# A change to a kernel

A Trainium2 kernel in raw Bass. Each change is traced through the code before it is run; then its result is given, and at the end why.

## The inputs

The reference program's inputs, by name, type and shape:

~~~text
L0_attn_a_x: float32 [2, 1024, 128]
L0_attn_a_Wq: float32 [128, 128]
L0_attn_a_Wk: float32 [128, 128]
L0_attn_a_Wv: float32 [128, 128]
L0_attn_a_Wo: float32 [128, 128]
L0_attn_b_fwd_a_logit: float32 [128]
L0_attn_b_fwd_Wx: float32 [128, 128]
L0_attn_b_fwd_bx: float32 [128]
L0_attn_b_fwd_Wgx: float32 [128, 128]
L0_attn_b_fwd_bgx: float32 [128]
L0_attn_b_fwd_Wga: float32 [128, 128]
L0_attn_b_fwd_bga: float32 [128]
L0_attn_b_fwd_Wo: float32 [128, 128]
L0_attn_b_fwd_bo: float32 [128]
L0_attn_b_bwd_a_logit: float32 [128]
L0_attn_b_bwd_Wx: float32 [128, 128]
L0_attn_b_bwd_bx: float32 [128]
L0_attn_b_bwd_Wgx: float32 [128, 128]
L0_attn_b_bwd_bgx: float32 [128]
L0_attn_b_bwd_Wga: float32 [128, 128]
L0_attn_b_bwd_bga: float32 [128]
L0_attn_b_bwd_Wo: float32 [128, 128]
L0_attn_b_bwd_bo: float32 [128]
L0_attn_b_ld_W: float32 [128, 128]
L0_attn_b_ld_b: float32 [128]
L0_ffn_weight: float32 [128, 128]
L0_ffn_alpha: float32 [1]
L0_ffn_bias: float32 [128]
L1_attn_a_Wq: float32 [128, 128]
L1_attn_a_Wk: float32 [128, 128]
L1_attn_a_Wv: float32 [128, 128]
L1_attn_a_Wo: float32 [128, 128]
L1_attn_a_bo: float32 [128]
L1_attn_b_W_query: float32 [16, 128, 8]
L1_attn_b_W_key: float32 [16, 128, 8]
L1_attn_b_W_val: float32 [16, 128, 8]
L1_attn_b_W_out: float32 [16, 8, 128]
L1_ffn_Wg: float32 [128, 8]
L1_ffn_We: float32 [128, 128]
L1_ffn_be: float32 [128]
~~~

## The kernel

This version passes the check below. Parts that the changes do not touch are left out, as marked.

~~~python
from contextlib import ExitStack
import numpy as np
import concourse.bass as bass
from concourse import mybir
ALU = mybir.AluOpType
ACT = mybir.ActivationFunctionType
AX = mybir.AxisListType
F32 = mybir.dt.float32
BF16 = mybir.dt.bfloat16
F16 = mybir.dt.float16
P = 128
B, S = 2, 1024
N = B * S
NC = N // 512
NT = N // P
H, D = 16, 8
# ... lines 17 to 20 left out
QT = P - 1 - 2 * HALF
WT = -(-S // QT)
QW = WT * QT
KW = WT * P
PADW = HALF + QW + HALF + 3
E = 8
CAP = N // E
NEG = -1.0e30
UNITS = B * H
KT = S // P
PAIRS = H // 2
KR = 48
# ... lines 33 to 37 left out
RUN_CHUNKS = ((0, 1), (2, 3), (0, 1), (2,), (3,))
# ... lines 39 to 51 left out
def build(nc, xT, weights, biases, wg, out, stages=8):
    with ExitStack() as ctx:
        def sb(name, shape, dt=F32):
            return ctx.enter_context(nc.sbuf_tensor(name, shape, dt))
        def sem(name):
            return ctx.enter_context(nc.semaphore(name))
        qw_dram = nc.dram_tensor("qw_dram", (KR, H, B * QW), BF16).ap()
        kw_dram = nc.dram_tensor("kw_dram", (KR + 2, H, B * KW), BF16).ap()
        mw_dram = nc.dram_tensor("mw_dram", (UNITS, 32, P), BF16).ap()
        ow_dram = nc.dram_tensor("ow_dram", (B, H, 32, 4 * OW), F32).ap()
        qf_dram = nc.dram_tensor("qf_dram", (KR, H, N), BF16).ap()
        kf_dram = nc.dram_tensor("kf_dram", (KR + 2, H, N), BF16).ap()
        m_dram = nc.dram_tensor("m_dram", (ALL_SLOTS // 2, 32, P), BF16).ap()
        o_dram = nc.dram_tensor("o_dram", (8, H, 32, 4, P), F32).ap()
        bank = [ctx.enter_context(nc.psum_tensor(f"bank{i}", [P, 512], F32)) for i in range(2)]
        wide = ctx.enter_context(nc.psum_tensor("wide", [P, 6, 512], F32))
# ... lines 68 to 71 left out
        xc, sq = xcsq[:, 0:N], xcsq[:, N:2 * N]
        xp = sb("xp", [P, B, PADW])
# ... lines 74 to 76 left out
        ident = sb("ident", [P, P])
# ... lines 78 to 102 left out
        scr = sb("scr", [P, B * KW + 3 * (KW + QW) // 2 + 1])
# ... lines 104 to 113 left out
        of = big[:, 6 * N:6 * N + 512].rearrange("p (n c) -> p n c", n=4)
# ... lines 115 to 125 left out
        onesb = sb("onesb", [P, 2 * H * B * KW // P], BF16)
        sel = sb("sel", [4 * H, 4, P])
# ... lines 128 to 135 left out
        o0 = sb("o0", [H, B, H, D + 1])
        o0s = sb("o0s", [H, B, D + 1])
        z0 = sb("z0", [H, B, H, D])
        q0x = sb("q0x", [H, B, 3])
        q0o = sb("q0o", [P, B])
        rg = big[:, 0:3 * N].rearrange("p (n t) -> p n t", n=3)
# ... lines 142 to 147 stand in the diff
        mw = sb("mw", [P, NT, E])
        moh = sb("moh", [P, NT * E])
        mloc = sb("mloc", [P, NT, E])
        mt1 = sb("mt1", [P, E, NT])
        mt2 = sb("mt2", [P, E, NT])
        mst = sb("mst", [P, 6, NT])
        mgate = sb("mgate", [P, NT])
        power = mst[:, 2, :]
        x_loaded, w_loaded = sem("x_loaded"), sem("w_loaded")
        c_steps = sem("c_steps")
# ... lines 158 to 185 left out
        mx_ready, mx_read = sem("mx_ready"), sem("mx_read")
# ... lines 187 to 189 left out
        pv_done, pv_evac = sem("pv_done"), sem("pv_evac")
# ... lines 191 to 196 left out
        g0a = sem("g0a")
        at_out, o_mm = sem("at_out"), sem("o_mm")
        f_mm = sem("f_mm")
        r_gelu, r_u_mm, r_u = sem("r_gelu"), sem("r_u_mm"), sem("r_u")
        r_gate_mm, r_gate, r_bias = sem("r_gate_mm"), sem("r_gate"), sem("r_bias")
# ... lines 202 to 208 stand in the diff
        def w(name):
            return W[:, WI[name], :]
        def bcol(name):
            return bias[:, BI[name]:BI[name] + 1]
        def xch(t, c):
# ... lines 214 to 216 left out
        def xn(c):
            b, o = c // 2, HALF + 512 * (c % 2)
            return xp[:, b, o:o + 512]
        def xnt(t):
            b, o = t // KT, HALF + P * (t % KT)
            return xp[:, b, o:o + P]
        QCH = ((0, 5), (5, 5), (10, 1))
        def chunks():
            for b in range(B):
                for t, n in QCH:
                    yield "q", b, xp[:, b, HALF + t * QT:HALF + (t + n) * QT], n * QT, t * QT
# ... lines 228 to 234 left out
        CBUF = 3
# ... lines 236 to 245 left out
        def place(i):
            blk, h = i % SLOTS // H, i % H
            return blk // 2, blk % 2, h // 2, 64 * (h % 2), h
        nst = min(stages, 8)
        MEANS = {0: 0}
# ... lines 251 to 260 stand in the diff
        START = (4 * 35, 4 * 67, 4 * 99, 4 * 115, 4 * ALL_SLOTS)
        LAST = RUNS - 1
        END = START[LAST] + TICK["add"] + 1
        FILL = {"sel": 26, "wo": 3, "mean1": 3, "var1": 6, "norm1": 4, "logits": 3, "gate": 8}
        STORE, LOAD = 17, (21, 23, 25, 27)
        def steps_at(tick):
            for r in range(RUNS):
                for name in TICK:
                    if name == "we1" and len(RUN_CHUNKS[r]) == 1:
                        continue
                    if tick - START[r] == TICK[name] and (r < 2 or TICK[name] <= TICK["add"]):
# ... lines 272 to 276 left out
        for tick in range(END):
            i, c = tick // 4, tick % 4
            if i < ALL_SLOTS:
                for t in (2 * c, 2 * c + 1):
                    s_index[i, t] = len(s_index)
            if i + AHEAD < ALL_SLOTS:
                m_index[i + AHEAD, c] = len(m_index)
            for r, name in steps_at(tick):
                if name in M_STEPS:
# ... lines 286 to 293 stand in the diff
            return sum(len(RUN_CHUNKS[a]) for a in range(r))
        block = ctx.enter_context(nc.Block())
        @block.sync
        def _(sp):
            for c in range(NC):
                sp.dma_start(xch(x, c), xT[:, 512 * c:512 * c + 512]).then_inc(x_loaded, 16)
# ... lines 300 to 304 left out
            for dram in (kw_dram, kf_dram):
                cols = dram.shape[2] * H * 2 // P
                sp.dma_start(dram[KR:KR + 2, :, :].rearrange("r h c -> (r h c)").rearrange("(p c) -> p c", c=cols),
                             onesb[:, 0:cols]).then_inc(ones_out, 16)
# ... lines 309 to 311 left out
            def windowed_attention():
# ... lines 313 to 328 left out
                def shift(u):
                    b, p, r, h = place_w(u)
                    sp.wait_ge(nm_out[u % 4], 16 * (u // 4 + 1))
                    rows = mw_dram[u, 0:2 * WT, 0:QT].rearrange("(a y) q -> a y q", a=2)
                    sp.dma_start(qopw[r + KR:r + KR + 2, p, QW * b:QW * b + QW].rearrange("a (y q) -> a y q", q=QT),
                                 rows).then_inc(nm_in[u % 8], 16)
                def heads_out(u):
                    b, p, r, h = place_w(u)
                    sp.wait_ge(pv_evac, u + 1)
                    sp.dma_start(ow_dram[b, h, :, :].rearrange("r (c q) -> c r q", c=4),
                                 ow[:, u % 4, :]).then_inc(o_out[u % 4], 16)
                def batch_in(b):
                    for j in range(4):
                        sp.wait_ge(o_out[j], 16 * H * (b + 1) // 4)
                    sp.dma_start(denw[:, b, :], ow_dram[b, :, D, 0:S].rearrange("h (g q) -> h g q", g=8)).then_inc(w_den, 16)
                    sp.dma_start(aT[:, S * b:S * b + S], ow_dram[b, :, 0:D, 0:S]).then_inc(w_in, 16)
# ... lines 345 to 380 left out
            def load_full(b, k, odd, p0, p1, group):
                dst, src, rows = (qop, qf_dram, KR) if k else (kop, kf_dram, KR + 2)
                r = 64 * odd
                sp.dma_start(dst[r:r + rows, p0:p1, S * b:S * b + S],
                             src[:, 2 * p0 + odd:2 * p1:2, S * b:S * b + S]).then_inc(op_in[group], 16)
            def full_attentions():
# ... lines 387 to 391 left out
                def shift(i):
# ... lines 393 to 395 left out
                    at, o = S * b + 512 * y, 8 * (i % 2)
# ... lines 397 to 402 left out
                def heads_out(i):
                    s = UNITS + i
                    sp.wait_ge(pv_evac, s + 1)
                    sp.dma_start(o_dram[i // H, i % H, :, :, :].rearrange("r c q -> c r q"), of[:, s % 4, :]).then_inc(o_out[s % 4], 16)
                def block_in(blk):
                    for j in range(4):
                        sp.wait_ge(o_out[j], 16 * (UNITS + H * (blk + 1)) // 4)
                    sp.dma_start(denf[:, blk % 4, :], o_dram[blk, :, D, :, :].rearrange("h c q -> c h q")).then_inc(o_den, 16)
                    at = 512 * (blk % 4)
                    sp.dma_start(aT[:, at:at + 512], o_dram[blk, :, 0:D, :, :].rearrange("h r c q -> h r (c q)")).then_inc(o_in[blk % 4], 16)
# ... lines 413 to 465 left out
        def _(pool):
            n = [0]
            def step(ins):
                n[0] += 1
                ins.then_inc(c_steps, 1)
                pool.wait_ge(c_steps, n[0])
# ... lines 472 to 485 left out
            pool.memset(onesb[:, :], 1.0).then_inc(ones_rows, 1)
# ... lines 487 to 524 left out
            def split_shift(s, nm, rows, j, at):
                n = nm.shape[1]
                first, second = nms[0:rows, j % 4, at:at + n], nms[0:rows, j % 4, at + n:at + 2 * n]
                if j >= 4:
                    pool.wait_ge(nm_turned, j - 3)
                pool.tensor_copy(first, nm).then_inc(nm_first, 1)
                pool.wait_ge(nm_first, s + 1)
                pool.tensor_tensor(second, nm, first, ALU.subtract).then_inc(nm_split, 1)
            def add_means(t):
                pool.wait_ge(mt_evac, t + 1)
                pool.tensor_tensor(mrow[:, :], mrow[:, :], mtmp[:, :], ALU.add).then_inc(mt_add, 1)
            if nst > 0:
                for u in range(UNITS):
                    pool.wait_ge(wx_read, len(WG) * (u + 1))
                    split_shift(u, nmw[0:QT, u % 4, :], QT, u, 0)
            def recurrent():
                pool.wait_ge(xn_ready, NC * 3)
                for c in range(NC):
                    pool.tensor_tensor(xch(x, c), xch(x, c), xn(c), ALU.add).then_inc(r_sum, 1)
                for n in range(2 * NC):
                    pool.wait_ge(r_decay, n + 1)
                    a = rb[:, 1, 512 * n:512 * n + 512]
                    pool.tensor_tensor(rc[:, 512 * n:512 * n + 512], a, a, ALU.mult).then_inc(r_square, 1)
                for i, (d, c) in enumerate(ORDER):
                    if c >= 2:
                        n = NC * d + c
                        pool.wait_ge(r_in, n + 1)
# ... lines 552 to 561 stand in the diff
                    for c in RUN_CHUNKS[r]:
                        pool.tensor_tensor(xch(sq, c), xch(xc, c), xch(xc, c), ALU.mult).then_inc(c_square, 1)
# ... lines 564 to 570 stand in the diff
                        pool.tensor_tensor(xch(x, c), xch(x, c), xch(xc, c), ALU.add).then_inc(c_x, 1)
                if name[0:4] == "part":
                    k, j = int(name[5] == "q"), int(name[6])
                    m = 4 * r + 2 * k + j
                    pool.wait_ge(mx_read, m_index[r, name[5:7]] + 1)
                    o = partf[:, k, :, 512 * j:512 * j + 512]
                    pool.tensor_copy(o[:, 1, :], res[:, m % 3, :]).then_inc(c_second, 1)
                    pool.wait_ge(c_second, m + 1)
                    pool.tensor_tensor(o[:, 2, :], res[:, m % 3, :], o[:, 1, :], ALU.subtract).then_inc(c_third, 1)
            for n in range(ALL_SLOTS):
                pool.wait_ge(mx_read, m_index[n, 3] + 1)
                split_shift(UNITS + n, nmf[:, n % 4, :], P, UNITS + n // 2, 8 * (1 - n % 2))
# ... lines 583 to 590 left out
        def _(pe):
            def mm(o, l, r, start=True, stop=True, **kw):
                return nc.tensor.matmul(o, l, r, start=start, stop=stop, **kw)
# ... lines 594 to 599 left out
            def layernorm(k, tracked, after=None):
# ... lines 601 to 620 left out
                def spread(c):
                    pe.wait_ge(ln_rstd, NC * k + c + 1)
                    if c == 0:
                        pe.wait_ge(mt_evac, tracked + 1)
                    else:
                        pe.wait_ge(xn_ready, NC * k + c)
                    for g in range(4):
                        ins = mm(bk(g)[:, P * c:P * c + P], rowsel[32 * g:32 * g + 32, :],
                                 ln_rstd_s[32 * g:32 * g + 32, P * c:P * c + P])
                    ins.then_inc(ln_b, 1)
# ... lines 631 to 647 left out
            def ternary():
                pe.wait_ge(tw, 1)
                pe.wait_ge(pv_evac, 7)
                mm(bk(6)[:, 408:410], meanw[:, :], bias[:, BI["ld_b"]:BI["ld_b"] + 2]).then_inc(b_mean, 1)
                mm(bk(6)[:, 400:401], ones[:, :], ts_[:, 0:1]).then_inc(tw_sum, 1)
            def project_window():
# ... lines 654 to 656 left out
                for n, (kind, b, mov, cols, at) in enumerate(chunks()):
                    if n >= CBUF:
                        was, count = free[n - CBUF]
                        if was == "v":
                            pe.wait_ge(part_v, count)
                        else:
                            pe.wait_ge(residue, count)
# ... lines 664 to 676 left out
            def project_full(layer):
                done = []
                for n, (kind, c, m) in enumerate(halves(layer)):
                    if n >= CBUF:
                        was, count = done[n - CBUF]
                        if was == "v":
                            pe.wait_ge(fp_v, count)
                        else:
                            pe.wait_ge(fp_res, count)
# ... lines 686 to 729 left out
            def windowed_attention():
# ... lines 731 to 744 left out
                def maximum(u, g, y):
                    b, p, r, h = place_w(u)
                    t = WG[g][0]
                    q0, k0 = QW * b + QT * y, KW * b + P * y
# ... lines 749 to 762 left out
                def scores(u, g, y):
                    b, p, r, h = place_w(u)
                    t = WG[g][0]
                    q0, k0 = QW * b + QT * y, KW * b + P * y
# ... lines 767 to 770 left out
                def values(u):
# ... lines 772 to 782 left out
                    if u >= 2:
                        pe.wait_ge(pv_evac, u - 1)
# ... lines 785 to 806 left out
                for u in range(UNITS):
# ... lines 808 to 810 left out
                    if u % 6 == 3:
                        pe.wait_ge(pv_evac, u - 1)
# ... lines 813 to 834 left out
            def full_attentions():
# ... lines 836 to 838 left out
                def entry(n):
                    if n >= 2:
                        pe.wait_ge(mx_read, n - 1)
# ... lines 842 to 846 left out
                def maximum(i, c, half):
# ... lines 848 to 854 left out
                    q0 = S * b + 512 * y + P * c
                    k0 = S * b + 512 * half
# ... lines 857 to 859 left out
                def scores(i, t):
                    b, y, p, r, h = place(i)
                    if t == 0:
                        pe.wait_ge(nm_in[(UNITS + i) % 8], 16 * ((UNITS + i) // 8 + 1))
                    q0, k0 = S * b + 512 * y, S * b + P * t
                    mm(score_entry(s_index[i, t]), kop[r:r + KR + 2, p, k0:k0 + P],
                       qop[r:r + KR + 2, p, q0:q0 + 512]).then_inc(sc_ready, 1)
                def values(i, t):
# ... lines 868 to 870 left out
                    if t == 0:
                        pe.wait_ge(pv_evac, UNITS + i)
                    for c in range(4):
                        ins = mm(bk(7)[32 * c:32 * c + D + 1, 0:P], V[:, b * KT + t, h, :],
                                 ptf[:, n % PTS, P * c:P * c + P], start=(t == 0), stop=(t == KT - 1),
                                 skip_group_check=True)
# ... lines 877 to 882 stand in the diff
                def chain(r, name):
                    chunks, layer = RUN_CHUNKS[r], RUN_LAYER[r]
                    b, t0, tiles = chunks[0] // 2, 4 * chunks[0], 4 * len(chunks)
                    if name in M_STEPS:
                        k = entry(m_index[r, name])
                    if name == "sel":
                        fill(r, FILL["sel"])
                        for j, c in enumerate(chunks):
                            blk = 4 * (layer - 1) + c
                            pe.wait_ge(o_rden, blk + 1)
                            for g in range(4):
                                ins = mm(wide[:, k + j, P * g:P * g + P], sel[:, g, :], rdenf[:, blk % 4, :])
                    if name == "wo":
                        fill(r, FILL["wo"])
                        pe.wait_ge(mx_read, m_index[r, "sel"] + 1)
                        for j, c in enumerate(chunks):
                            ins = mm(wide[:, k + j, :], w("wo%d" % layer), xch(aT, c))
                    if name in ("mean1", "mean2"):
                        if name == "mean1":
                            fill(r, FILL["mean1"])
                            pe.wait_ge(mx_read, m_index[r, "wo"] + 1)
                        for j, c in enumerate(chunks):
                            if name == "mean2":
                                pe.wait_ge(c_x, summed(r) + j + 1)
                            ins = mm(wide[:, k + j, :], meanw[:, :], xch(x, c))
                    if name in ("var1", "var2"):
                        fill(r, FILL["var1"])
                        pe.wait_ge(c_square, squares(r, name) + len(chunks))
                        for g in range(4):
# ... lines 912 to 921 stand in the diff
                        for g in range(4):
                            ins = mm(wide[32 * g:32 * g + E, k, 0:32 * tiles], wgs[:, :],
                                     columns(xp[:, b, HALF:HALF + S], t0 % KT, tiles, g))
                    if name in ("we0", "we1"):
                        pe.wait_ge(mx_read, m_index[r, "norm1"] + 1)
                        mm(score_entry(s_index[r, name]), w("we"), xn(chunks[int(name[2])])).then_inc(sc_ready, 1)
                    if name == "count":
                        pe.wait_ge(c_onehot, r + 1)
                        hot = moh[:, E * t0:E * (t0 + tiles)]
                        mm(wide[:, k, 0:tiles * E], tri[:, :], hot)
# ... lines 932 to 941 stand in the diff
                    if name in ("v0", "v1"):
                        pe.wait_ge(mx_read, m_index[r, "norm2"] + 1)
                        o = score_entry(s_index[r, name])
                        for t in range(4):
                            ins = mm(o[:, P * t:P * t + P], xnt(t0 + 4 * int(name[1]) + t), w("wv2"))
# ... lines 947 to 955 left out
                for tick in range(END):
# ... lines 957 to 962 left out
                    if tick == 4 * ALL_SLOTS:
                        for t in range(KT - LAG, KT):
                            values(ALL_SLOTS - 1, t)
                        pe.wait_ge(pv_evac, UNITS + ALL_SLOTS)
# ... lines 967 to 971 left out
            def project_out_window():
                pe.wait_ge(wx_read, len(WG) * UNITS)
                pe.wait_ge(moe_const, 1)
                for c in range(NC):
                    pe.wait_ge(w_rden, c // 2 + 1)
                    if c == 3:
                        pe.wait_ge(ws_exp, len(WG) * UNITS)
# ... lines 979 to 981 left out
                pe.wait_ge(pv_evac, UNITS)
# ... lines 983 to 1057 left out
        def _(act):
# ... lines 1059 to 1091 left out
            def project_window():
                act.wait_ge(xn_ready, NC)
                for b in range(B):
                    act.copy(xwin[:, b, :, P - 1:P],
                             xp[:, b, HALF:HALF + 1].unsqueeze(1).broadcast_to((P, WT, 1))).then_inc(win_first, 1)
                def second(m, r, o):
# ... lines 1098 to 1124 left out
            def project_full(layer):
                def second(k, c, m):
# ... lines 1127 to 1156 left out
            def windowed_attention():
# ... lines 1158 to 1167 left out
                def values_out(u):
# ... lines 1169 to 1171 left out
                    fn(ow[:, u % 4, :], bk(6 + u % 2)[:, 0:OW], ACT.Copy).then_inc(pv_evac, 1)
# ... lines 1173 to 1178 left out
            def full_attentions():
# ... lines 1180 to 1191 left out
                def chain(r, name):
                    chunks = RUN_CHUNKS[r]
                    ts = slice(4 * chunks[0], 4 * chunks[-1] + 4)
# ... lines 1195 to 1214 left out
                    if name in ("v0", "v1"):
                        e, t0 = s_index[r, name], 4 * chunks[int(name[1])]
# ... lines 1217 to 1275 left out
        def _(dve):
            def tt(o, a, b, op):
                return nc.vector.tensor_tensor(o, a, b, op)
            def layernorm(k):
                def centre(c):
                    dve.wait_ge(ln_mean, NC * MEANS[k] + c + 1)
                    tt(xch(x, c), xch(x, c), bk(MEAN[c % 2]), ALU.subtract).then_inc(ln_cent, 1)
# ... lines 1283 to 1285 left out
                def normalise(c):
                    dve.wait_ge(ln_b, NC * k + c + 1)
                    tt(quarters(xn(c)), quarters(xch(x, c)), wide[:, 0:4, P * c:P * c + P], ALU.mult).then_inc(xn_ready, 1)
# ... lines 1289 to 1294 left out
            def centre_weights():
                for i, name in enumerate(CENTRED + ("tern",)):
# ... lines 1297 to 1299 left out
                    nc.vector.tensor_reduce(wsum[:, i:i + 1], v, AX.X, ALU.add).then_inc(w_sum, 1)
                dve.wait_ge(w_sum, 3)
                nc.vector.tensor_scalar(wmean[:, :], wsum[:, :], 1.0 / P, None, ALU.mult).then_inc(w_scaled, 1)
                dve.wait_ge(w_scaled, 1)
                for i, name in enumerate(CENTRED + ("tern",)):
                    v = tern[:, :] if name == "tern" else w(name)
                    nc.vector.tensor_scalar(v, v, wmean[:, i:i + 1], None, ALU.subtract).then_inc(w_centred, 1)
            def centre_biases():
# ... lines 1308 to 1312 left out
                tt(b, b, m, ALU.subtract).then_inc(b_centred, 1)
                dve.wait_ge(b_centred, 1)
                tt(bmean[:, :], bmean[:, :], bk(6)[:, 409:410], ALU.add).then_inc(b_sum, 1)
# ... lines 1316 to 1318 left out
            def ternary():
                dve.wait_ge(tw_sum, 1)
                nc.vector.tensor_scalar(ts_[:, 1:2], bk(6)[:, 400:401], 1.0 / (P * P), 0.7,
                                        ALU.mult, ALU.mult).then_inc(tw, 1)
                dve.wait_ge(tw, 2)
                nc.vector.tensor_scalar(ts_[:, 2:3], ts_[:, 1:2], -1.0, None, ALU.mult).then_inc(tw, 1)
                dve.wait_ge(tw, 3)
                nc.vector.tensor_scalar(tg[:, 0, :], w("tern"), ts_[:, 1:2], bcol("alpha"), ALU.is_gt, ALU.mult)
                nc.vector.tensor_scalar(tg[:, 1, :], w("tern"), ts_[:, 2:3], bcol("alpha"), ALU.is_lt,
                                        ALU.mult).then_inc(tw, 1)
                dve.wait_ge(tw, 4)
                tt(tern[:, :], tg[:, 0, :], tg[:, 1, :], ALU.subtract).then_inc(tw, 1)
            def project_window():
                def windows(b):
# ... lines 1333 to 1336 left out
                    nc.vector.tensor_copy(xwin[:, b, WT - 1, QT:P - 1], xp[:, b, QW:QW + over]).then_inc(win_ready, 1)
                dve.wait_ge(xn_ready, NC)
                windows(0)
                def third(m, r, o):
                    dve.wait_ge(part2, m + 1)
                    tt(o[:, 2, :], r, o[:, 1, :], ALU.subtract).then_inc(part3, 1)
                before = None
                m = 0
                for n, (kind, b, _, cols, at) in enumerate(chunks()):
                    if kind == "v" and b == 0 and at == 0:
                        windows(1)
                    if kind != "v":
# ... lines 1349 to 1352 left out
                        tt(r, bk(n % CBUF)[:, 0:cols], o[:, 0, :], ALU.subtract).then_inc(residue, 1)
# ... lines 1354 to 1359 left out
            def project_full(layer):
                def third(k, c, m):
                    dve.wait_ge(fp_second, m + 1)
                    o = partf[:, k, :, 512 * (c % 2):512 * (c % 2) + 512]
                    tt(o[:, 2, :], res[:, m % 3, :], o[:, 1, :], ALU.subtract).then_inc(fp_third, 1)
                before = None
                for n, (kind, c, m) in enumerate(halves(layer), 3 * NC * (layer - 1)):
                    if kind != "v":
# ... lines 1368 to 1371 left out
                        tt(res[:, m % 3, :], bk(4 + n % CBUF), partf[:, k, 0, 512 * (c % 2):512 * (c % 2) + 512],
                           ALU.subtract).then_inc(fp_res, 1)
# ... lines 1374 to 1382 left out
            def zero_maximum(b):
# ... lines 1384 to 1392 left out
                nc.vector.tensor_scalar(s0s[:, b, 1:2], s0s[:, b, 0:1], -SCALE, None, ALU.mult).then_inc(g0v, 1)
# ... lines 1394 to 1397 left out
            def zero_divide():
                dve.wait_ge(g0, 4)
                k = 6
                for b in range(B):
                    tt(o0[:, b, :, :], bk(7)[0:H, 160 * b:160 * b + H * (D + 1)].rearrange("p (h d) -> p h d", h=H),
                       hmaskT[:, :, :], ALU.mult).then_inc(g0v, 1)
                dve.wait_ge(g0v, 6)
                for b in range(B):
                    nc.vector.tensor_reduce(o0s[:, b, :], o0[:, b, :, :].rearrange("p h d -> p d h"), AX.X,
                                            ALU.add).then_inc(g0v, 1)
# ... lines 1408 to 1410 left out
                    nc.vector.tensor_scalar(o0s[:, b, 0:D], o0s[:, b, 0:D], s0s[:, b, 2:3], None,
                                            ALU.mult).then_inc(g0v, 1)
                    dve.wait_ge(g0v, k + 3)
                    tt(z0[:, b, :, :], hmaskT[:, :, 0:D], o0s[:, b, 0:D].unsqueeze(1).broadcast_to((H, H, D)),
                       ALU.mult).then_inc(g0v, 1)
                    k += 4
            def zero_out():
                dve.wait_ge(g0, 5)
                dve.wait_ge(pv_evac, 4)
                nc.vector.tensor_copy(q0o[:, :], bk(7)[:, 400:400 + B]).then_inc(g0v, 1)
            def turn(j, s):
# ... lines 1422 to 1461 left out
            def true_x():
                dve.wait_ge(mt_spread, 1)
                dve.wait_ge(b_sum, 1)
                for c in range(NC):
                    v = quarters(xch(x, c))
                    nc.vector.scalar_tensor_tensor(v, wide[:, 0:4, P * c:P * c + P], bmean[:, 0:1], v, ALU.add,
                                                   ALU.add).then_inc(x_out, 1)
            def full_attentions():
                count = [0]
                def d(ins):
                    count[0] += 1
                    ins.then_inc(c_dve, 1)
                    dve.wait_ge(c_dve, count[0])
                def maximum(i, c):
# ... lines 1476 to 1478 left out
                    nc.vector.tensor_reduce(nmf[:, i % 4, c:c + 1],
                                            wide[:, k:k + 2, :].rearrange("p g c -> p (g c)"), AX.X, ALU.max,
                                            negate=True).then_inc(mx_read, 1)
                def reciprocal(blk):
                    dve.wait_ge(o_den, 16 * (blk + 1))
                    v = denf[:, blk % 4, :]
                    if blk < 4:
                        d(nc.vector.tensor_scalar(v, v, DEN_EPS, None, ALU.add))
                    nc.vector.reciprocal(rdenf[:, blk % 4, :], v).then_inc(o_rden, 1)
                def chain(r, name):
                    chunks, layer = RUN_CHUNKS[r], RUN_LAYER[r]
                    b, t0, tiles = chunks[0] // 2, 4 * chunks[0], 4 * len(chunks)
                    span, ts = slice(P * t0, P * (t0 + tiles)), slice(t0, t0 + tiles)
                    if name in M_STEPS:
                        n = m_index[r, name]
# ... lines 1494 to 1499 stand in the diff
                        return mst[:, i, ts]
                    def wide8(t):
                        return t.unsqueeze(2).broadcast_to((P, tiles, E))
                    shifted, hot = me[:, ts, :], mw[:, ts, :]
                    onehot = moh[:, E * t0:E * (t0 + tiles)].rearrange("p (t e) -> p t e", e=E)
                    if name == "sel":
                        for c in chunks:
                            dve.wait_ge(o_in[c], 16 * layer)
                        tt(aT[:, span], aT[:, span], both, ALU.mult).then_inc(mx_read, 1)
                    if name == "wo":
                        if layer == 1:
                            nc.vector.scalar_tensor_tensor(x[:, span], both, bcol("bo"), x[:, span], ALU.add,
                                                           ALU.add).then_inc(mx_read, 1)
                        else:
                            tt(x[:, span], both, x[:, span], ALU.add).then_inc(mx_read, 1)
                    if name in ("mean1", "mean2"):
                        tt(xc[:, span], x[:, span], both, ALU.subtract).then_inc(mx_read, 1)
                    if name in ("var1", "var2"):
                        d(nc.vector.transpose(turned(tiles), wide[:, k, 0:32 * tiles]))
# ... lines 1519 to 1525 stand in the diff
                        d(nc.vector.tensor_reduce(small(0), logits, AX.X, ALU.max))
                        tt(shifted, logits, wide8(small(0)), ALU.subtract)
                        tt(hot, logits, wide8(small(0)), ALU.is_equal).then_inc(mx_read, 1)
                    if name == "onehot":
                        dve.wait_ge(mx_read, m_index[r, "logits"] + 1)
                        d(tt(hot, hot, rank[:, ts, :], ALU.mult))
                        d(nc.vector.tensor_reduce(small(4), hot, AX.X, ALU.max))
                        tt(onehot, hot, wide8(small(4)), ALU.is_equal).then_inc(c_onehot, 1)
                    if name == "total":
                        dve.wait_ge(c_exp, r + 1)
                        d(nc.vector.tensor_reduce(small(1), shifted, AX.X, ALU.add))
                        d(nc.vector.reciprocal(small(3), small(1)))
                    if name == "count":
                        before = wide[:, k, 0:tiles * E].rearrange("p (t e) -> p t e", e=E)
                        totals = wide[:, k + 1, 0:tiles * E].rearrange("p (t e) -> p e t", e=E)
                        d(nc.vector.tensor_copy(mt1[:, :, ts], totals))
                        d(nc.vector.tensor_tensor_scan(mt2[:, :, :].rearrange("p e t -> p (e t)"),
                                                       keep[:, :, :].rearrange("p e t -> p (e t)"),
                                                       mt1[:, :, :].rearrange("p e t -> p (e t)"), 0.0, ALU.mult, ALU.add))
                        d(tt(mt2[:, :, ts], mt2[:, :, ts], mt1[:, :, ts], ALU.subtract))
                        tt(mloc[:, ts, :], before, mt2[:, :, ts].rearrange("p e t -> p t e"), ALU.add).then_inc(mx_read, 1)
                        dve.wait_ge(mx_read, n + 1)
                        d(nc.vector.scalar_tensor_tensor(mloc[:, ts, :], mloc[:, ts, :], float(CAP), onehot, ALU.is_le,
                                                         ALU.mult))
                        d(nc.vector.tensor_reduce(small(5), mloc[:, ts, :], AX.X, ALU.add))
                        tt(mgate[:, ts], small(5), small(3), ALU.mult).then_inc(c_gate, 1)
# ... lines 1552 to 1558 stand in the diff
                    if name in ("k0", "k1", "q0", "q1"):
                        q, j = int(name[0] == "q"), int(name[1])
                        m = 4 * r + 2 * q + j
                        dve.wait_ge(c_first, m + 1)
                        if m >= 3:
                            dve.wait_ge(c_third, m - 2)
                        tt(res[:, m % 3, :], wide[:, k, :], partf[:, q, 0, 512 * j:512 * j + 512],
                           ALU.subtract).then_inc(mx_read, 1)
                for i in range(AHEAD):
                    for c in range(4):
                        maximum(i, c)
                        if c == 0 and i and i % 2 == 0:
                            turn(UNITS + i // 2 - 1, UNITS + i - 1)
# ... lines 1572 to 1585 left out
            def add_projection():
                for c in range(NC):
                    dve.wait_ge(w_in, 16 * (c // 2 + 1))
                    dve.wait_ge(rb_mm, c + 1)
                    tt(xch(aT, c), xch(aT, c), bk(c), ALU.mult).then_inc(at_out, 1)
# ... lines 1591 to 1594 left out
                for c in range(NC):
                    dve.wait_ge(o_mm, c + 1)
                    tt(xch(x, c), bk(4 + c), xch(x, c), ALU.add).then_inc(x_new, 1)
            def ffn(k):
                for c in range(NC):
                    dve.wait_ge(f_mm, NC * k + c + 1)
                    nc.vector.scalar_tensor_tensor(xch(x, c), bk(4 + c), bcol("ffn_b"), xch(x, c), ALU.add,
                                                   ALU.add).then_inc(x_new, 1)
            def recurrent():
                tt(eas[:, 2:3], bcol("f_bo"), bcol("b_bo"), ALU.add).then_inc(r_bias, 1)
                dve.wait_ge(r_bias, 1)
                nc.vector.tensor_scalar(eas[:, 3:4], eas[:, 2:3], 0.5, None, ALU.mult).then_inc(r_bias, 1)
                dve.wait_ge(ea_ready, 2)
                for d in range(2):
                    for c in range(NC):
                        n = NC * d + c
                        at = 512 * n
                        dve.wait_ge(r_gate, 2 * n + 2)
                        a = rb[:, 1, at:at + 512]
                        nc.vector.tensor_scalar(a, a, eas[:, d:d + 1], None, ALU.mult).then_inc(r_decay, 1)
                        g = rb[:, 0, at:at + 512]
                        tt(g, g, rg[:, 1 + d, 512 * c:512 * c + 512], ALU.mult).then_inc(r_in, 1)
                def scan(d, b):
                    at = N * d + S * b
# ... lines 1619 to 1621 left out
                    nc.vector.tensor_tensor_scan(h, a, g, 0.0, ALU.mult, ALU.add).then_inc(r_scan, 1)
                dve.wait_ge(r_decay, 2 * NC)
                dve.wait_ge(r_in, 2 * NC)
                for i, (d, c) in enumerate(ORDER[0:NC]):
                    at = 512 * (NC * d + c)
                    dve.wait_ge(r_root, i + 1)
                    g = rb[:, 0, at:at + 512]
                    tt(g, g, rc[:, at:at + 512], ALU.mult).then_inc(r_in, 1)
# ... lines 1630 to 1635 left out
                for c in range(NC):
                    dve.wait_ge(r_out_mm, c + 1)
                    nc.vector.scalar_tensor_tensor(rg[:, 0, 512 * c:512 * c + 512], bk(c), 0.5, xn(c), ALU.mult,
                                                   ALU.add).then_inc(r_y, 1)
                for c in range(NC):
                    dve.wait_ge(r_ld_mm, c + 1)
                    dve.wait_ge(r_sum, c + 1)
                    nc.vector.scalar_tensor_tensor(xch(x, c), bk(4 + c), bcol("ld_b"), xch(x, c), ALU.add,
                                                   ALU.add).then_inc(x_new, 1)
# ... lines 1645 to 1661 left out
def kernel(**inputs):
# ... lines 1663 to 1665 left out
    def rows(name):
# ... lines 1667 to 1690 left out
~~~

## The check

Each version is built for the chip and then run in the instruction-level simulator with its race detector on. The run must end, and the outputs must be finite and agree with the reference within bounds. A version can fail by a data race, a semaphore race, a deadlock, NaN or inf, wrong values, a read of memory that it has not written, or a refusal by the build. The simulator fills memory that was never written with NaN and refuses most reads of bytes that still belong to an earlier tile. The race detector takes semaphore waits and drains, with what follows from them, as order. Queue order serves between TensorE's matmuls and transposes, except in the row-tile case below; on another engine it does not order a compute instruction's write after an earlier compute instruction's read, whatever the distance. It also counts as data races, when nothing orders them, two engines on one PSUM bank and 32-partition quadrant, reads included; two matmuls from different row tiles of one tiling mode into one bank and quadrant; and two Pool instructions in which different Q7 cores both read or both write the same 16 partitions, the cores being counted from each operand's start partition. A wait on an engine's compute instruction covers its earlier compute instructions. Most reads of SBUF or PSUM bytes last written under another tensor's name are refused, padding included.

## Change 1, to the kernel above

~~~diff
--- before.py
+++ after.py
@@ -142,6 +142,8 @@
         rb = big[:, 3 * N:7 * N].rearrange("p (n t) -> p n t", n=2)
         rc = xcsq
         tall = scr[:, 5 * S:5 * S + 256].rearrange("p (t j) -> p t j", j=32)
+        parts = scr[:, 5 * S + 256:5 * S + 384].bitcast(BF16)
+        rows = scr[:, 5 * S + 384:5 * S + 512].bitcast(BF16)
         mgb = scr[:, 3072:3072 + S]
         lns = sb("lns", [P, 2, NT])
         me = sb("me", [P, NT, E])
@@ -202,7 +204,8 @@
         r_decay, r_in, r_square, r_root = sem("r_decay"), sem("r_in"), sem("r_square"), sem("r_root")
         r_drive, r_scan, r_sum = sem("r_drive"), sem("r_scan"), sem("r_sum")
         r_out_mm, r_y, r_gelu2, r_ld_mm = sem("r_out_mm"), sem("r_y"), sem("r_gelu2"), sem("r_ld_mm")
-        c_dve, c_square, c_rstd = sem("c_dve"), sem("c_square"), sem("c_rstd")
+        c_dve, c_square = sem("c_dve"), sem("c_square")
+        c_parts, c_turned = sem("c_parts"), sem("c_turned")
         c_exp, c_onehot, c_gate, c_x = sem("c_exp"), sem("c_onehot"), sem("c_gate"), sem("c_x")
         c_first, c_second, c_third = sem("c_first"), sem("c_second"), sem("c_third")
         x_out, stored = sem("x_out"), sem("stored")
@@ -251,10 +254,11 @@
         TRACK, MEAN = 0, (7, 1)
         CENTRED = ("wo0", "ld")
         ORDER = [(d, c) for b in range(B) for d in range(2) for c in (2 * b, 2 * b + 1)]
-        TICK = {"sel": 0, "wo": 3, "mean1": 6, "square1": 8, "var1": 12, "rstd1": 13, "norm1": 15, "logits": 19,
-                "onehot": 21, "exp": 22, "we0": 22, "we1": 23, "total": 24, "count": 25, "gate": 30, "add": 33,
-                "mean2": 40, "square2": 42, "var2": 47, "rstd2": 48, "norm2": 51, "k0": 53, "part_k0": 55,
-                "k1": 56, "part_k1": 58, "q0": 59, "part_q0": 61, "q1": 62, "part_q1": 64, "v0": 63, "v1": 64}
+        TICK = {"sel": 0, "wo": 3, "mean1": 6, "square1": 8, "var1": 12, "rstd1": 13, "turn1": 15, "norm1": 17, "logits": 20,
+                "onehot": 22, "exp": 23, "we0": 23, "we1": 24, "total": 25, "count": 26, "split": 28, "turn": 30,
+                "gate": 32, "add": 35, "mean2": 39, "square2": 40, "var2": 44, "rstd2": 45, "turn2": 47, "norm2": 49,
+                "k0": 52, "part_k0": 54, "k1": 55, "part_k1": 57, "q0": 58, "part_q0": 60, "q1": 61, "part_q1": 63,
+                "v0": 62, "v1": 63}
         M_STEPS = ("sel", "wo", "mean1", "var1", "norm1", "logits", "count", "gate", "mean2", "var2", "norm2",
                    "k0", "k1", "q0", "q1")
         S_STEPS = ("we0", "we1", "v0", "v1")
@@ -286,8 +290,8 @@
                     m_index[r, name] = len(m_index)
                 if name in S_STEPS:
                     s_index[r, name] = len(s_index)
-        def norms(r, name):
-            return (2 * r if r < 2 else 2 + r) + int(name[-1]) - 1
+        def spreads(r, name):
+            return 3 * min(r, 2) + 2 * max(r - 2, 0) + {"norm1": 0, "gate": 1, "norm2": 2}[name]
         def squares(r, name):
             return sum(len(RUN_CHUNKS[a]) * (2 if a < 2 else 1) for a in range(r)) + len(RUN_CHUNKS[r]) * (int(name[-1]) - 1)
         def summed(r):
@@ -552,10 +556,25 @@
                         pool.wait_ge(r_root, i + 1)
                         g = rb[:, 0, 512 * n:512 * n + 512]
                         pool.tensor_tensor(g, g, rc[:, 512 * n:512 * n + 512], ALU.mult).then_inc(r_drive, 1)
+            pool.wait_ge(pv_evac, UNITS)
+            pool.memset(parts[:, :], 0.0).then_inc(c_steps, 1)
             for t in range(1, 5):
                 add_means(t)
                 if t == 2:
                     recurrent()
+            def split_parts(s, v, rest):
+                n = v.shape[1]
+                first, second, third = [parts[:, 8 * i:8 * i + 33 * (n - 1) + 1:33] for i in range(3)]
+                if s:
+                    pool.wait_ge(c_turned, s)
+                pool.wait_ge(c_parts, 5 * s + 1)
+                pool.tensor_copy(first, v).then_inc(c_parts, 1)
+                pool.wait_ge(c_parts, 5 * s + 2)
+                pool.tensor_tensor(rest, v, first, ALU.subtract).then_inc(c_parts, 1)
+                pool.wait_ge(c_parts, 5 * s + 3)
+                pool.tensor_copy(second, rest).then_inc(c_parts, 1)
+                pool.wait_ge(c_parts, 5 * s + 4)
+                pool.tensor_tensor(third, rest, second, ALU.subtract).then_inc(c_parts, 1)
             def chain(r, name):
                 if name in ("square1", "square2") and r != LAST:
                     pool.wait_ge(mx_read, m_index[r, "mean" + name[-1]] + 1)
@@ -564,7 +583,14 @@
                 if name in ("rstd1", "rstd2"):
                     ts = slice(4 * RUN_CHUNKS[r][0], 4 * RUN_CHUNKS[r][-1] + 4)
                     pool.wait_ge(mx_read, m_index[r, "var" + name[-1]] + 1)
-                    pool.tensor_tensor(lns[:, 1, ts], lns[:, 0, ts], power[:, ts], ALU.pow).then_inc(c_rstd, 1)
+                    v = lns[:, 1, ts]
+                    pool.tensor_tensor(v, lns[:, 0, ts], power[:, ts], ALU.pow).then_inc(c_parts, 1)
+                    split_parts(spreads(r, "norm" + name[-1]), v, lns[:, 0, ts])
+                if name == "split":
+                    ts = slice(4 * RUN_CHUNKS[r][0], 4 * RUN_CHUNKS[r][-1] + 4)
+                    pool.wait_ge(c_gate, r + 1)
+                    pool.tensor_copy(lns[:, 1, ts], mgate[:, ts]).then_inc(c_parts, 1)
+                    split_parts(spreads(r, "gate"), lns[:, 1, ts], lns[:, 0, ts])
                 if name == "add" and r != LAST:
                     pool.wait_ge(mx_read, m_index[r, "gate"] + 1)
                     for c in RUN_CHUNKS[r]:
@@ -877,6 +903,13 @@
                     ins.then_inc(pv_done, 1)
                 def columns(v, t0, tiles, g):
                     return v[:, P * t0:P * (t0 + tiles)].rearrange("p (t g j) -> p t g j", g=4, j=32)[:, :, g, :]
+                def spread(k, tiles, s):
+                    pe.wait_ge(c_turned, s + 1)
+                    o = wide[:, k:k + 2, :].rearrange("p b c -> p (b c)")
+                    for g in range(4):
+                        ins = mm(o[:, 32 * tiles * g:32 * tiles * (g + 1)], onesb[32 * g:32 * g + 32, 0:P],
+                                 rows[32 * g:32 * g + 32, 0:32 * tiles])
+                    return ins
                 def fill(r, count):
                     if r == LAST:
                         keep_busy(count, bk(7))
@@ -912,10 +945,7 @@
                             ins = mm(wide[32 * g:32 * g + 32, k, 0:32 * tiles], meanw[:, 0:32], columns(sq, t0, tiles, g))
                     if name in ("norm1", "norm2"):
                         fill(r, FILL["norm1"])
-                        pe.wait_ge(c_rstd, norms(r, name) + 1)
-                        for t in range(tiles):
-                            ins = mm(wide[:, k + t // 4, P * (t % 4):P * (t % 4) + P],
-                                     lns[:, 1, t0 + t:t0 + t + 1].broadcast_to((P, P)), ident[:, :])
+                        ins = spread(k, tiles, spreads(r, name))
                     if name == "logits":
                         fill(r, FILL["logits"])
                         pe.wait_ge(mx_read, m_index[r, "norm1"] + 1)
@@ -932,10 +962,7 @@
                         ins = mm(wide[:, k + 1, 0:tiles * E], ones[:, :], hot)
                     if name == "gate":
                         fill(r, FILL["gate"])
-                        pe.wait_ge(c_gate, r + 1)
-                        for t in range(tiles):
-                            ins = mm(wide[:, k + t // 4, P * (t % 4):P * (t % 4) + P],
-                                     mgate[:, t0 + t:t0 + t + 1].broadcast_to((P, P)), ident[:, :])
+                        ins = spread(k, tiles, spreads(r, name))
                     if name in ("k0", "k1", "q0", "q1"):
                         pe.wait_ge(mx_read, m_index[r, "norm2"] + 1)
                         ins = mm(wide[:, k, :], w("w%s2" % name[0]), xn(2 * b + int(name[1])))
@@ -1494,6 +1521,14 @@
                         dve.wait_ge(mx_ready, n + 1)
                         k = 2 * (n % 2)
                         both = wide[:, k:k + len(chunks), :].rearrange("p g c -> p (g c)")
+                    def by_group(v):
+                        return v.rearrange("p (t g j) -> p t g j", g=4, j=32)
+                    def grouped(v):
+                        return v.rearrange("p (g t j) -> p t g j", g=4, j=32)
+                    if name[0:4] == "turn":
+                        s = spreads(r, "norm" + name[4:] if name[4:] else "gate")
+                        dve.wait_ge(c_parts, 5 * s + 5)
+                        nc.vector.transpose(rows[:, 0:32 * tiles], parts[:, 0:32 * tiles]).then_inc(c_turned, 1)
                     def turned(n):
                         return tall[:, 0:n, :].rearrange("p t j -> p (t j)")
                     def small(i):
@@ -1519,7 +1554,8 @@
                         nc.vector.tensor_scalar(lns[:, 0, ts], tall[:, 0:tiles, 0], LN_EPS, None, ALU.add).then_inc(mx_read, 1)
                     if name in ("norm1", "norm2"):
                         at = HALF + P * (t0 % KT)
-                        tt(xp[:, b, at:at + P * tiles], xc[:, span], both, ALU.mult).then_inc(mx_read, 1)
+                        tt(by_group(xp[:, b, at:at + P * tiles]), by_group(xc[:, span]), grouped(both),
+                           ALU.mult).then_inc(mx_read, 1)
                     if name == "logits":
                         d(nc.vector.transpose(turned(tiles), wide[:, k, 0:32 * tiles]))
                         logits = tall[:, 0:tiles, 0:E]
@@ -1552,7 +1588,7 @@
                     if name == "gate":
                         dve.wait_ge(sc_exp, s_index[r, "we%d" % (len(chunks) - 1)] + 1)
                         v = mgb[:, 0:P * tiles]
-                        tt(xc[:, span], both, v, ALU.mult).then_inc(mx_read, 1)
+                        tt(by_group(xc[:, span]), grouped(both), by_group(v), ALU.mult).then_inc(mx_read, 1)
                     if name == "add" and r == LAST:
                         dve.wait_ge(mx_read, m_index[r, "gate"] + 1)
                         tt(x[:, span], x[:, span], xc[:, span], ALU.add).then_inc(c_x, 1)
~~~

### Trace

1. The diff, hunk by hunk.
   - Buffers: `parts` and `rows` are bf16 views of `scr` at fp32 columns 5376:5504 and 5504:5632, each [128, 256].
   - Semaphores: `c_rstd` goes; `c_parts` and `c_turned` come.
   - `TICK`: new steps `turn1`, `split`, `turn`, `turn2`; other ticks shift.
   - `norms` is replaced by `spreads`.
   - Pool: a memset of `parts`, `split_parts`, `rstd` extended, `split` added.
   - PE: `spread(k, tiles, s)` replaces per-tile broadcasts in `norm1`, `norm2` and `gate`; it writes `wide` banks k and k+1.
   - DVE: the `turn` steps, plus regrouped views in `norm` and `gate`.

2. Space and names. `QCH` covers 11 tiles, so WT = 11 and KW = 1408. Five tiles fit one bank, so QT is at most 102, and 11 tiles covering 1024 need at least 94. `scr` then holds at least 2816 + 3·(1408+1034)/2 + 1 = 6480 columns, so 5632 is inside. `tall` ends at 5376 and `mgb` at 4096, so neither overlaps. All are one tensor's name. Other users of `scr` are in left-out lines; `pool.wait_ge(pv_evac, UNITS)` puts the memset after the last windowed evacuation.

3. Is the layout arithmetic right? `parts[:, 8*i : 8*i+33*(n-1)+1 : 33]` puts tile t of part i at column 33t+8i, which is block t, column t+8i within it. For t = 7, i = 2 that is 247, block 7 (224:256), column 23. The 32×32 block transpose gives `rows[32g+t+8i, 32t+j] = parts[32g+j, 33t+8i]`. A sum over the 32 partitions of group g yields first+second+third of v[32g+j, t]; the rest are zeros from the memset. A run with n = 4 rewrites the same positions in blocks 0 to 3 and transposes only 128 columns. `grouped` reads "(g t j)" and `by_group` "(t g j)", both giving t, g, j. The values agree.

4. `c_parts` counts: one for the pow or copy, four in `split_parts`, so five per spread. Spread 0 waits 1, 2, 3, 4 and DVE waits 5; spread 2 (run 0, `norm2`) waits 11 to 14, then 15. `spreads`: run 0 gives 0, 1, 2; run 1 gives 3, 4, 5; run 2 gives 6, 7; run 4 gives 10, 11. Run 0 lasts 140 to 203, before run 1 at 268; run 2 starts at 396 and ends its add at 431, before 460. Issue order thus matches numbering. All increments come from Pool, so the waits are unambiguous.

5. Are `parts` or `rest` overwritten too early? `pool.wait_ge(c_turned, s)` precedes the next write of `parts`; the transpose s-1 has finished by then. It had waited for 5(s-1)+5, which covers Pool's own reads of `rest`. The first `split_parts` follows the memset without a wait, but both start at partition 0, so each core keeps its 16 partitions, and DVE's wait on a later Pool instruction covers the memset.

6. `rows` across two turns: DVE runs `turn1` (15), `norm1` (17), `turn` (30). `norm1` waits on `mx_ready`, after PE's spread, before DVE rewrites `rows`. That write-after-read is ordered. `rows` is filled before PE reads it by `pe.wait_ge(c_turned, s + 1)`, and that chain passes through Pool, which memset `onesb` earlier. `onesb` has 2·16·2·1408/128 = 704 columns, so 0:P exists. Both matmul operands are bf16 and the output is fp32; legal.

7. `steps_at` with r ≥ 2 keeps ticks up to `add` = 35: `turn1`, `split` and `turn` are kept, `turn2` at 47 is dropped with `norm2`. Neither Pool nor DVE meets a missing partner. Removal of `c_rstd` took PE's direct wait on the pow; `c_turned` implies it.

8. The PE writes:
   `o = wide[:, k:k + 2, :].rearrange("p b c -> p (b c)")`,
   `ins = mm(o[:, 32 * tiles * g:32 * tiles * (g + 1)], onesb[32 * g:32 * g + 32, 0:P], rows[32 * g:32 * g + 32, 0:32 * tiles])`.
   Contraction is 32 rows starting at partition 32g, so the four matmuls sit in row tiles 0, 32, 64, 96 of one tiling mode. M is 128, so each output covers all four quadrants.
   - Run 0, tiles = 8: 256 columns each. g = 0 writes 0:256 and g = 1 writes 256:512, both bank k; g = 2 and 3 share bank k+1.
   - Run 3, one chunk, tiles = 4: 128 columns each; g = 0 to 3 all fall in bank k.
   Does anything order g = 0 before g = 1? The loop holds no wait and no increment; the only `pe.wait_ge` stands before it. Queue order does not serve across row tiles, and the Trainium skill's PSUM page says different row tiles cannot access one bank at the same time and that two such writes into one bank and quadrant raise the collision. Disjoint columns do not help, since the conflict is by bank and quadrant.

9. Contrast with the kernel's other uses. The layernorm `spread(c)` also contracts 32-row tiles, but writes `bk(g)`, and its reader takes `wide[:, 0:4, ...]`, one bank per g. `var1` and `logits` use full 128-row operands with outputs at partitions 32g, which are column tiles in different quadrants. `sel` contracts all 64 rows from one start. The removed broadcasts contracted all 128 partitions, so they had one row tile. The sharing of a bank by several row tiles with no order between them is new in this hunk.

10. Weighing. Layout, counts, lifetimes and space hold as printed. The spread at run 0 `norm1` places row tiles 0 and 32 in one bank and the same quadrants with no order between them; this is met on every schedule, at the first chain's `norm1`. The forecast is a data race reported on those matmuls, before any value check.

Verdict before the run: it fails with a data race (chance of passing: 4 in 100).

### Result

The version failed with a data race.

~~~text
PsumBankConflict: PSUM bank conflict (core 0): PE WRITE(wide) and the earlier PE WRITE(wide) both use PSUM bank 2, partitions 0-31, and nothing orders them: the earlier instruction is PE instruction #3791 and engine PE is only synchronized with PE instructions through #3778. PSUM collision: two Tensor Engine matmuls from different row tiles (stationary operands at SBUF partitions 0 and 32, tiling mode 32x128) write the same PSUM bank quadrant (partitions 0-127 and 0-127) without ordering. The PE array runs different row tiles of one tiling mode concurrently; on trn2 this is NRT error 1004 (PSUM_COLLISION) at 4 or more fp32 columns per matmul and silently wrong sums at 1-2 columns.
Prior Instruction I-7518 :  PE Matmult wait:S[c_turned]>=1 out=[dt.float32@wide_set:[[3072, 128], [1, 256]]] in=[dt.bfloat16@scr_set+11008:[[12992, 32], [1, 256]], dt.bfloat16@onesb_set:[[704, 32], [1, 128]]] start_tensor_calc=True stop_tensor_calc=True tile_size=(32, 128) tile_position=(0, 0) 
Current Instruction I-7519 :  PE Matmult out=[dt.float32@wide_set+256:[[3072, 128], [1, 256]]] in=[dt.bfloat16@scr_set+426752:[[12992, 32], [1, 256]], dt.bfloat16@onesb_set+22528:[[704, 32], [1, 128]]] start_tensor_calc=True stop_tensor_calc=True tile_size=(32, 128) tile_position=(32, 0) 
~~~

## Trying a fix

Step 8 found this fault. PE I-7518 (stationary partition 0, `wide` 0:256) and I-7519 (partition 32, `wide` 256:512) are its g = 0 and g = 1 at the first `norm1`. This repair orders the row tiles within `spread`, which has only two banks per entry.

~~~diff
--- before.py
+++ after.py
@@ -206,5 +206,5 @@
         r_out_mm, r_y, r_gelu2, r_ld_mm = sem("r_out_mm"), sem("r_y"), sem("r_gelu2"), sem("r_ld_mm")
         c_dve, c_square = sem("c_dve"), sem("c_square")
-        c_parts, c_turned = sem("c_parts"), sem("c_turned")
+        c_parts, c_turned, c_group = sem("c_parts"), sem("c_turned"), sem("c_group")
         c_exp, c_onehot, c_gate, c_x = sem("c_exp"), sem("c_onehot"), sem("c_gate"), sem("c_x")
         c_first, c_second, c_third = sem("c_first"), sem("c_second"), sem("c_third")
@@ -908,6 +908,10 @@
                     o = wide[:, k:k + 2, :].rearrange("p b c -> p (b c)")
                     for g in range(4):
+                        if g:
+                            pe.wait_ge(c_group, 3 * s + g)
                         ins = mm(o[:, 32 * tiles * g:32 * tiles * (g + 1)], onesb[32 * g:32 * g + 32, 0:P],
                                  rows[32 * g:32 * g + 32, 0:32 * tiles])
+                        if g < 3:
+                            ins.then_inc(c_group, 1)
                     return ins
                 def fill(r, count):
~~~

Each later row tile now starts after the previous one completes, whether four share a bank or two do. Every spread adds three increments, and `spreads` numbers them in issue order, so 3s + 1 to 3s + 3 are met exactly; the fourth matmul keeps its outer increment. Entry reuse is already ordered by `mx_read`. One more semaphore is taken from a partly hidden total. A second fault in the new Pool or DVE steps could have been hidden, though their printed waits close. Chance of passing: 82 in 100.

The patched version passed the check.

The run confirms that the waits on `c_group` order the row tiles and that nothing else in the change fails the check; the patched version was not run on a chip. The patch cures the fault and gives up the overlap of the four row tiles. With eight tiles the wait at g = 2 is more order than needed, since g = 1 and g = 2 write different banks. That the fourth matmul has an outer increment rests on left-out lines.

## Why change 1 failed

The rule, in the message and on the Trainium skill's PSUM page, is that matmuls from different row tiles of one tiling mode may not write one bank and quadrant unordered, and disjoint columns do not help. Before the change the broadcasts contracted all 128 partitions against `ident`, so they shared one row tile.

The fault is real on a chip too: the skill page measures error 1004 for such pairs from 4 columns up, and here there are 256. Not run on a chip.

The trace in hindsight. Step 8 decided it, with the right pair, the right 256 columns and the missing order; step 10 placed it at run 0's `norm1`, which `wait:S[c_turned]>=1` confirms.

Step 5 goes wrong at "follows the memset without a wait". `pool.wait_ge(c_parts, 5 * s + 1)` stands before the first write of `parts` in `split_parts`; it waits on the later pow, which covers the earlier memset.

Step 2's bound of 6480 columns holds: the message's 12992 bf16 is 6496 fp32 columns. Step 9 leans on left-out lines for `bk`. The layout and regrouped views of step 3, the counts of step 4 and the kept and dropped steps of step 7 stand unchanged in the patched version.

To carry over. When matmuls of one tiling mode contract different slices of the partitions, check that outputs of different row tiles never share a PSUM bank and quadrant without an order between them, even at disjoint columns.
